# A change to a kernel

A Trainium2 kernel in raw Bass. Each change is traced through the code before it is run; then its result is given, and at the end why.

## The inputs

The reference program's inputs, by name, type and shape:

~~~text
x: float32 [1, 128, 128]
ctx_1024: float32 [1, 2048, 128]
mask_Bx1x1xS2_if1: int32 [1, 1, 1, 2048]
L0_xattn_w_sim: float32 [384]
L0_xattn_b_sim: float32 [1]
L0_xattn_W_qv: float32 [512, 128]
L0_xattn_b_qv: float32 [128]
L0_attn_Wq: float32 [128, 128]
L0_attn_bq: float32 [128]
L0_attn_Wk: float32 [128, 128]
L0_attn_bk: float32 [128]
L0_attn_Wv: float32 [128, 128]
L0_attn_bv: float32 [128]
L0_attn_Wo: float32 [128, 128]
L0_attn_bo: float32 [128]
L0_ffn_q_w: float32 [128, 128]
L0_ffn_q_b: float32 [128]
L0_ffn_k_w: float32 [128, 64]
L0_ffn_k_b: float32 [64]
L0_ffn_v_w: float32 [128, 64]
L0_ffn_v_b: float32 [64]
L0_ffn_o_w: float32 [128, 128]
L0_ffn_o_b: float32 [128]
L0_ffn_router_w: float32 [128, 8]
L0_ffn_router_b: float32 [8]
L0_ffn_w1: float32 [8, 128, 256]
L0_ffn_b1: float32 [8, 256]
L0_ffn_w2: float32 [8, 256, 128]
L0_ffn_b2: float32 [8, 128]
L1_xattn_Wq: float32 [128, 128]
L1_xattn_bq: float32 [128]
L1_xattn_Wk: float32 [128, 128]
L1_xattn_bk: float32 [128]
L1_xattn_Wv: float32 [128, 128]
L1_xattn_bv: float32 [128]
L1_xattn_Wo: float32 [128, 128]
L1_xattn_bo: float32 [128]
L1_attn_qkv_weight: float32 [384, 128]
L1_attn_proj_weight: float32 [128, 128]
L1_attn_proj_bias: float32 [128]
L1_ffn_q_nw: float32 [255, 128]
L1_ffn_q_nb: float32 [255]
L1_ffn_q_w1: float32 [256, 128, 16]
L1_ffn_q_b1: float32 [256, 16]
L1_ffn_q_w2: float32 [256, 16, 128]
L1_ffn_q_b2: float32 [256, 128]
L1_ffn_k_nw: float32 [255, 128]
L1_ffn_k_nb: float32 [255]
L1_ffn_k_w1: float32 [256, 128, 16]
L1_ffn_k_b1: float32 [256, 16]
L1_ffn_k_w2: float32 [256, 16, 128]
L1_ffn_k_b2: float32 [256, 128]
L1_ffn_v_nw: float32 [255, 128]
L1_ffn_v_nb: float32 [255]
L1_ffn_v_w1: float32 [256, 128, 16]
L1_ffn_v_b1: float32 [256, 16]
L1_ffn_v_w2: float32 [256, 16, 128]
L1_ffn_v_b2: float32 [256, 128]
L1_ffn_f_nw: float32 [255, 128]
L1_ffn_f_nb: float32 [255]
L1_ffn_f_w1: float32 [256, 128, 16]
L1_ffn_f_b1: float32 [256, 16]
L1_ffn_f_w2: float32 [256, 16, 128]
L1_ffn_f_b2: float32 [256, 128]
L2_xattn_W_q: float32 [128, 128]
L2_xattn_W_k: float32 [128, 128]
L2_xattn_W_v: float32 [128, 128]
L2_xattn_W_o: float32 [128, 128]
L2_xattn_b_o: float32 [128]
L2_attn_Wqkv: float32 [384, 128]
L2_attn_Wout: float32 [128, 128]
L2_attn_Wpos: float32 [16, 4]
L2_attn_coeffs: float32 [4, 101]
L2_ffn_ln1_scale: float32 [128]
L2_ffn_ln1_bias: float32 [128]
L2_ffn_w_qkv: float32 [128, 384]
L2_ffn_b_qkv: float32 [384]
L2_ffn_w_attnproj: float32 [128, 128]
L2_ffn_b_attnproj: float32 [128]
L2_ffn_ln2_scale: float32 [128]
L2_ffn_ln2_bias: float32 [128]
L2_ffn_w_gate: float32 [128, 8]
L2_ffn_b_gate: float32 [8]
L2_ffn_w_fc: float32 [8, 128, 512]
L2_ffn_b_fc: float32 [8, 512]
L2_ffn_w_fcproj: float32 [8, 512, 128]
L2_ffn_b_fcproj: float32 [8, 128]
L3_xattn_w_kv: float32 [128, 2048]
L3_xattn_w_q: float32 [128, 1024]
L3_xattn_w_out1: float32 [1024, 128]
L3_xattn_w_out2: float32 [128, 128]
L3_xattn_gamma: float32 [128]
L3_attn_Wq: float32 [128, 128]
L3_attn_Wk: float32 [128, 128]
L3_attn_Wv: float32 [128, 128]
L3_attn_Wm1: float32 [32, 128]
L3_attn_bm1: float32 [32]
L3_attn_Wm2: float32 [16, 32]
L3_attn_bm2: float32 [16]
L3_attn_Wproj: float32 [128, 128]
L3_attn_Wfc: float32 [512, 128]
L3_attn_Wcp: float32 [128, 512]
L3_ffn_conf_w: float32 [8, 128]
L3_ffn_conf_b: float32 [8]
L3_ffn_gate_w: float32 [8, 512, 128]
L3_ffn_up_w: float32 [8, 512, 128]
L3_ffn_down_w: float32 [8, 128, 512]
L3_ffn_wealth: float32 [8]
~~~

## The kernel

This version passes the check below. Parts that the changes do not touch are left out, as marked.

~~~python
from contextlib import ExitStack
import numpy as np
import concourse.bass as bass
from concourse import mybir
F32 = mybir.dt.float32
BF16 = mybir.dt.bfloat16
F32R = mybir.dt.float32r
I32 = mybir.dt.int32
ALU = mybir.AluOpType
ACT = mybir.ActivationFunctionType
AX = mybir.AxisListType
P = 128
CTX = 2048
KT_N = CTX // P
BANK = 512
NB = CTX // BANK
H = 16
# ... lines 18 to 20 left out
DEPTH = 8
# ... lines 22 to 65 left out
STAGES = ("l0x", "l0a", "l0f", "l1x", "l1a", "l1f", "l2x", "l2a", "l2f", "l3x", "l3a", "l3f")
# ... lines 67 to 70 left out
        self.sem, self.order, self.value, self.taken = sem, [], {}, 0
    def plan(self, *names):
        for n in names:
            assert n not in self.value, n
            self.order.append(n)
            self.value[n] = len(self.order)
    def at(self, name):
        return self.value[name]
    def now(self, name):
        assert self.order[self.taken] == name, (self.order[self.taken], name)
        self.taken += 1
        return 1
def build(nc, dram, out, scratch):
    ctx = ExitStack()
    with ctx:
# ... lines 86 to 89 left out
        ps = ctx.enter_context(nc.psum_tensor("banks", [P, 8, BANK], F32))
# ... lines 91 to 100 left out
        probs = sb("probs", [P, 2, CTX])
        probsT_at = -(-nc.sbuf_base // 32) * 32
        probsT = sb("probsT", [P, 4, BANK])
        xs = sb("xs", [P, 2, P])
        xb = sb("xb", [P, P])
        xn = sb("xn", [P, P])
        xnT = sb("xnT", [P, P])
        tA = sb("tA", [P, P])
        tB = sb("tB", [P, P])
        tC = sb("tC", [P, P])
        tD = sb("tD", [P, P])
        tE = sb("tE", [P, P])
        tF = sb("tF", [P, P])
        tG = sb("tG", [P, P])
        st = sb("st", [P, 6])
        mv = sb("mv", [P, 4])
        half = sb("half", [P, 2])
        one = sb("one", [P, P])
# ... lines 119 to 147 left out
        at = {}
# ... lines 149 to 187 left out
        T, V, A, G = (Steps(sem(n)) for n in ("tensor_steps", "vector_steps", "scalar_steps", "gpsimd_steps"))
        PS, PU, PV, PX = (Steps(sem(n)) for n in ("peak_scores", "turned_scores", "weighed_units", "turned_shifts"))
        VM, VL, VQ, VO = (Steps(sem(n)) for n in ("peaks_found", "quad_peaks", "shifts_placed", "quads_taken"))
        GX, AP_ = (Steps(sem(n)) for n in ("shifts_split", "units_weighted"))
# ... lines 192 to 200 left out
        def vl(dve, ins):
            linked["v"] += 1
            ins.then_inc(v_link, 1)
            dve.wait_ge(v_link, linked["v"])
# ... lines 205 to 218 left out
        def mm(o, lhsT, rhs, start=True, stop=True):
            return nc.tensor.matmul(o, lhsT, rhs, start=start, stop=stop)
# ... lines 221 to 224 left out
        x_at = {n: i % 2 for i, n in enumerate(STAGES)}
# ... lines 226 to 236 left out
        def load(name, dst, src):
            load_n[name] = load_n.get(name, 0) + 16
            nc.sync.dma_start(dst, src).then_inc(loads[name], 16)
# ... lines 240 to 244 left out
            load("first", tiles["first"][:, :], dram["first"])
# ... lines 246 to 277 left out
        def keep(n, bank):
            for _ in range(n):
                mm(ps[:, bank, 0:P], identb[:, :], identb[:, :])
# ... lines 281 to 285 left out
        def norm_vector(dve, tag, src, eps=EPS):
            vl(dve, nc.vector.bn_stats(st[:, :], src))
            vl(dve, nc.vector.bn_aggr(mv[:, 0:2], st[:, :]))
            nc.vector.tensor_scalar(mv[:, 2:3], mv[:, 1:2], eps, None, ALU.add).then_inc(V.sem, V.now(tag + ".var"))
            dve.wait_ge(G.sem, G.at(tag + ".rstd"))
            nc.vector.tensor_scalar(xn[:, :], src, mv[:, 0:1], mv[:, 3:4], ALU.subtract,
                                    ALU.mult).then_inc(V.sem, V.now(tag + ".xn"))
        def norm_gpsimd(pool, tag):
            pool.wait_ge(V.sem, V.at(tag + ".var"))
            nc.gpsimd.tensor_tensor(mv[:, 3:4], mv[:, 2:3], half[:, 0:1], ALU.pow).then_inc(G.sem, G.now(tag + ".rstd"))
        def turn_plan(tag):
            T.plan(tag + ".turned")
            V.plan(tag + ".T")
        def turn_tensor(pe, tag, src, ready, bank=7, n=P):
            pe.wait_ge(V.sem, V.at(ready))
            tr(ps[0:n, bank, 0:P], src, P).then_inc(T.sem, T.now(tag + ".turned"))
        def turn_vector(dve, tag, dst, bank=7, n=P):
            dve.wait_ge(T.sem, T.at(tag + ".turned"))
            nc.vector.tensor_copy(dst[0:n, :], ps[0:n, bank, 0:P]).then_inc(V.sem, V.now(tag + ".T"))
# ... lines 305 to 314 left out
        def end_vector(dve, tag, src, base, ready):
            dve.wait_ge(T.sem, T.at(ready))
            nc.vector.tensor_tensor(xs[:, 1 - x_at[tag], :], src, base, ALU.add).then_inc(V.sem, V.now(tag + ".x"))
# ... lines 318 to 392 left out
        def evacuate(eng, tag, g, c):
# ... lines 394 to 396 left out
            if c < SCALAR_TURNS:
                nc.scalar.copy(probsT[:, c, :], ps[:, 5 + c % 2, :]).then_inc(A.sem, A.now((tag, "e", g, c)))
            else:
                nc.vector.tensor_copy(probsT[:, c, :], ps[:, 5 + c % 2, :]).then_inc(V.sem, V.now((tag, "e", g, c)))
        def ctx_vector(dve, tag, nh, scale, between=None):
            def largest(h):
# ... lines 403 to 407 left out
                nc.vector.tensor_scalar(nmax[:, h:h + 1], small[:, 4:5], scale, None, ALU.mult).then_inc(
# ... lines 409 to 417 left out
        def ctx_scalar(act, tag, nh, scale):
            for g in range(nh):
# ... lines 420 to 422 left out
                for b in QUARTERS:
                    nc.scalar.activation(probs[:, g % 2, b * BANK:(b + 1) * BANK], ring(g, b), ACT.Exp,
                                         bias=nmax[:, g:g + 1], scale=scale,
# ... lines 426 to 442 left out
        def heads_tensor(pe, tag, base, q, k, wv):
# ... lines 444 to 447 left out
            mm(ps[:, 6, 0:P], xnT[:, :], wv).then_inc(T.sem, T.now(tag + ".v"))
# ... lines 449 to 453 left out
        def self_tensor(pe, tag, first=None):
# ... lines 455 to 487 left out
        def self_vector(dve, tag, scale):
            for g in range(4):
# ... lines 490 to 492 left out
                if g % 2:
                    vl(dve, nc.vector.tensor_reduce(m4, s, AX.X, ALU.max))
                    nc.vector.tensor_scalar(m4, m4, -scale, None, ALU.mult).then_inc(V.sem, V.now((tag, "sub", g)))
# ... lines 496 to 504 left out
            nc.vector.tensor_copy(probs[:, 1, 0:BANK], U).then_inc(V.sem, V.now(tag + ".gathered"))
            dve.wait_ge(T.sem, T.at(tag + ".fold"))
            vl(dve, nc.vector.reciprocal(tA[:, :], ps[:, 5, 0:P]))
            nc.vector.tensor_tensor(tB[:, :], ps[:, 4, 0:P], tA[:, :], ALU.mult).then_inc(V.sem, V.now(tag + ".o"))
        def self_scalar(act, tag, scale):
            for g in range(4):
                act.wait_ge(V.sem, V.at((tag, "sub", g)))
                p = probs[:, 1, g * BANK:(g + 1) * BANK]
                if g % 2:
                    for j in range(4):
                        h = 4 * g + j
                        m = nc.scalar.activation(probs[:, 1, h * P:(h + 1) * P], ps[:, g, j * P:(j + 1) * P], ACT.Exp,
                                                 scale=scale, bias=nmax[:, h:h + 1])
# ... lines 518 to 520 left out
            for g in (1, 3):
                act.wait_ge(T.sem, T.at((tag, "t", g)))
                nc.scalar.copy(probsT[:, g, :], ps[:, 4 + g % 2, :]).then_inc(A.sem, A.now((tag, "e", g)))
        def queries_scalar(act, tag, which, scale=1.0):
            act.wait_ge(T.sem, T.at(tag + ".q"))
            if which is None:
                nc.scalar.activation(probs[:, 0, 0:BANK], ps[:, 4, :], ACT.Copy, scale=scale).then_inc(
# ... lines 528 to 530 left out
            for t in range(4):
                m = nc.scalar.activation(qT4[:, t, :], ps[:, 4, t * P:(t + 1) * P], ACT.Identity,
                                         bias=spread_bias[:, which, t:t + 1])
# ... lines 534 to 540 left out
            vl(dve, nc.vector.tensor_tensor(small2[:, :], small2[:, :], at["before"], ALU.mult))
# ... lines 542 to 582 left out
        def moe_scalar(act, tag, func, bias):
            for g in range(tag_groups[tag]):
# ... lines 585 to 590 left out
                else:
                    if g >= 2:
                        act.wait_ge(T.sem, T.at((tag, "o", g - 2)))
                    for j in range(4):
                        m = nc.scalar.activation(probs[:, 1, o + j * P:o + (j + 1) * P], ps[:, g % 2, j * P:(j + 1) * P],
                                                 func, bias=bias[:, 4 * g + j:4 * g + j + 1])
# ... lines 597 to 647 left out
        def l0x():
# ... lines 649 to 670 left out
            def _(pe):
# ... lines 672 to 695 left out
                mm(ps[:, 0, 128:129], tC[0:1, :], one[0:1, 0:1]).then_inc(T.sem, T.now("l0x.batt"))
# ... lines 697 to 701 left out
                mm(ps[:, 5, 0:P], tB[:, :], ident).then_inc(T.sem, T.now("l0x.rd"))
# ... lines 703 to 746 left out
            def _(act):
                act.wait_ge(G.sem, G.at("const"))
                for t in range(4):
                    nc.scalar.copy(keys_r["l1x"][96:128, t, :].rearrange("p (a b) -> p a b", b=P),
                                   bc(one[96:128, :], 1, [32, KT_N, P])).then_inc(A.sem, A.now(("shown", t)))
# ... lines 752 to 756 left out
            def _(pool):
# ... lines 758 to 803 left out
                m.then_inc(G.sem, G.now("wide"))
        def l0a():
# ... lines 806 to 821 left out
            def _(pe):
# ... lines 823 to 830 left out
                mm(ps[:, 5, 300:301], one[96:97, :], seen[96:97, 1:2]).then_inc(T.sem, T.now("mask.any"))
# ... lines 832 to 838 left out
                mm(ps[:, 0, 0:P], tB[:, :], tC[:, :]).then_inc(T.sem, T.now("l0a.kv"))
# ... lines 840 to 842 left out
                pe.wait_ge(V.sem, V.at("l0a.kv"))
                mm(ps[:, 4, 0:P], tD[:, :], tE[:, :]).then_inc(T.sem, T.now("l0a.c"))
                keep(4, 6)
                pe.wait_ge(V.sem, V.at("l0a.c"))
                mm(ps[:, 6, 0:P], tF[:, :], at["w_l0a_o"]).then_inc(T.sem, T.now("l0a.y"))
            def rotate(dve, src, bias, dst, name):
# ... lines 849 to 855 left out
                nc.vector.tensor_tensor(dst[:, :], dst[:, :], tF[:, :], ALU.add).then_inc(V.sem, V.now(name))
                dve.wait_ge(V.sem, V.at(name))
            @on("dve")
            def _(dve):
# ... lines 860 to 865 left out
                nc.vector.tensor_tensor(tC[:, :], ps[:, 4, 0:P], at["l0a_bv"], ALU.add).then_inc(V.sem, V.now("l0a.v"))
# ... lines 867 to 876 left out
                dve.wait_ge(T.sem, T.at("l0a.kv"))
                nc.vector.scalar_tensor_tensor(tD[:, :], ps[:, 0, 0:P], 1.0 / np.sqrt(8.0), at["bm8"], ALU.mult,
                                               ALU.mult).then_inc(V.sem, V.now("l0a.kv"))
                keys_vector(dve, "l1x", at["l1x_bk"], 2, 2, shared)
                dve.wait_ge(T.sem, T.at("l0a.c"))
                nc.vector.tensor_copy(tF[:, :], ps[:, 4, 0:P]).then_inc(V.sem, V.now("l0a.c"))
# ... lines 883 to 892 left out
        def l0f():
# ... lines 894 to 911 left out
            def _(pe):
                pe.wait_ge(G.sem, G.at("wide"))
# ... lines 914 to 925 left out
                mm(ps[:, 7, 0:P], tB[:, :], at["w_l0f_o"]).then_inc(T.sem, T.now("l0f.mla"))
# ... lines 927 to 934 left out
            def _(dve):
# ... lines 936 to 951 left out
                nc.vector.tensor_tensor(tC[:, :], ps[:, 7, 0:P], at["l0f_ob"], ALU.add).then_inc(V.sem, V.now("l0f.mla"))
# ... lines 953 to 985 left out
        def route_gpsimd(pool, tag):
            s = small4
            pool.wait_ge(V.sem, V.at(tag + ".rmax"))
            nc.gpsimd.tensor_tensor(s[:, 0:8], euler[:, :], s[:, 0:8], ALU.pow).then_inc(G.sem, G.now(tag + ".rexp"))
        def mix_vector(dve, tag, comb, base, biases=True):
# ... lines 991 to 996 left out
            for e in range(E):
                last = e == E - 1
                dst = xs[:, 1 - x_at[tag], :] if last else (tE, tF)[e % 2][:, :]
# ... lines 1000 to 1006 left out
        def keys_tensor(pe, tag, wk, b, bank):
            mm(ps[:, bank, :], wk, ctxT[:, b * BANK:(b + 1) * BANK]).then_inc(T.sem, T.now((tag, "kp", b)))
# ... lines 1009 to 1035 left out
        def value_scalar(act, tag, b, bank):
            act.wait_ge(T.sem, T.at((tag, "vp", b)))
            o = values_t[:, 4 * b * VW:4 * (b + 1) * VW].rearrange("p (u w) -> p u w", w=PW)
            nc.scalar.copy(o[:, :, 0:16], ps[:, bank, :].rearrange("p (u w) -> p u w", w=16)).then_inc(
# ... lines 1040 to 1043 left out
        def key_scalar(act, b):
# ... lines 1045 to 1047 left out
            nc.scalar.copy(keysT[:, c], ps[:, KEY_BANKS[b], :]).then_inc(A.sem, A.now(("l2x", "k", b)))
# ... lines 1049 to 1061 left out
        def cross(tag, before, w, scale, masked, q_bias, v_bias, o_bias, pack):
# ... lines 1063 to 1103 left out
            def _(pe):
# ... lines 1105 to 1227 left out
                mm(ps[:, 3, 0:P], tB[:, :], w("o")).then_inc(T.sem, T.now(tag + ".y"))
# ... lines 1229 to 1291 left out
            def _(act):
# ... lines 1293 to 1312 left out
                for u in range(last):
# ... lines 1314 to 1316 left out
                    nc.scalar.activation(probs[:, u % 8 // 4, u % 4 * BANK:(u % 4 + 1) * BANK], ps[:, 4 + u % 3, :], ACT.Exp,
                                         scale=seen[:, 0:1] if masked else scale).then_inc(AP_.sem, AP_.now((tag, u)))
# ... lines 1319 to 1337 left out
        def l1a():
# ... lines 1339 to 1350 left out
            def _(pe):
# ... lines 1352 to 1358 left out
                mm(ps[:, 2, 0:P], xnT[:, :], w[:, 2 * P:3 * P]).then_inc(T.sem, T.now("l1a.qkv"))
# ... lines 1360 to 1362 left out
                mm(ps[:, 4, 0:P], tB[:, :], one[:, :]).then_inc(T.sem, T.now("l1a.kv"))
                keep(7, 7)
                pe.wait_ge(V.sem, V.at("l1a.kv"))
                mm(ps[:, 5, 0:P], tA[:, :], tD[:, :])
                mm(ps[:, 6, 0:P], tA[:, :], tE[:, :]).then_inc(T.sem, T.now("l1a.num"))
# ... lines 1368 to 1373 left out
            def _(dve):
# ... lines 1375 to 1379 left out
                nc.vector.tensor_scalar(tC[:, :], ps[:, 2, 0:P], 0.0, None, ALU.max).then_inc(V.sem, V.now("l1a.qkv"))
                dve.wait_ge(T.sem, T.at("l1a.kv"))
                nc.vector.tensor_tensor(tD[:, :], ps[:, 3, 0:P], at["bm4"], ALU.mult)
                nc.vector.tensor_tensor(tE[:, :], ps[:, 4, 0:P], at["bm4"], ALU.mult).then_inc(V.sem, V.now("l1a.kv"))
# ... lines 1384 to 1386 left out
                nc.vector.tensor_tensor(tF[:, :], ps[:, 5, 0:P], tF[:, :], ALU.mult).then_inc(V.sem, V.now("l1a.o"))
# ... lines 1388 to 1514 left out
        def walk_vector(dve, first, count, name, place=0):
# ... lines 1516 to 1524 left out
            for d in range(1, DEPTH):
                w = 2 ** d
                dst = paths[:, 0:count, :] if d == DEPTH - 1 else \
# ... lines 1528 to 1540 left out
            if first:
                nc.vector.tensor_scalar(leaf_no[:, 4 + first:4 + first + count], at_leaf, 2.0, None, ALU.mult).then_inc(
                    V.sem, V.now(name + ".even"))
                nc.vector.tensor_scalar(leaf_no[:, 8 + first:8 + first + count], at_leaf, 2.0, 1.0, ALU.mult, ALU.add)
            nc.vector.tensor_copy(leaf_no[:, first:first + count], at_leaf).then_inc(V.sem, V.now(name))
        def logits(j):
            return ps[:, 1 + j, 0:NODES]
        def l1f():
# ... lines 1549 to 1572 left out
            turn_plan("l1f.y")
# ... lines 1574 to 1581 left out
            def _(pe):
# ... lines 1583 to 1588 left out
                turn_tensor(pe, "l1f.xh", tA[:, :], "l1f.xh")
                loaded(pe, "node")
                pe.wait_ge(V.sem, V.at("l1f.xh.T"))
                mm(logits(0), xnT[:, :], nodew[:, 0:NODES]).then_inc(T.sem, T.now("l1f.nodeq"))
                for j in range(1, 3):
                    m = mm(logits(j), xnT[:, :], nodew[:, j * NODES:(j + 1) * NODES])
# ... lines 1595 to 1598 left out
                mm(ps[:, 0, 0:P], tC[:, :], tD[:, :]).then_inc(T.sem, T.now("l1f.s"))
                keep(14, 2)
                pe.wait_ge(A.sem, A.at("l1f.p"))
                tr(ps[:, 7, 0:P], tF[:, :]).then_inc(T.sem, T.now("l1f.p.turned"))
                tree_tensor(pe, "v")
                pe.wait_ge(V.sem, V.at("l1f.v"))
                mm(ps[:, 1, 0:P], tG[:, :], tE[:, :]).then_inc(T.sem, T.now("l1f.av"))
                keep(6, 2)
                turn_tensor(pe, "l1f.y", tB[:, :], "l1f.y", 7)
                keep(6, 2)
                pe.wait_ge(V.sem, V.at("l1f.y.T"))
                mm(logits(0), xnT[:, :], nodew[:, 3 * NODES:4 * NODES]).then_inc(T.sem, T.now("l1f.nodef"))
# ... lines 1611 to 1614 left out
            def _(dve):
                dve.wait_ge(V.sem, V.at("l1a.x"))
                norm_vector(dve, "l1f", xs[:, x_at[tag], :])
                dve.wait_ge(V.sem, V.at("l1f.xn"))
                vl(dve, nc.vector.bn_stats(st[:, :], xn[:, :]))
                vl(dve, nc.vector.bn_aggr(mv[:, 0:2], st[:, :]))
                nc.vector.tensor_scalar(mv[:, 2:3], mv[:, 1:2], P / (P - 1.0), None,
                                        ALU.mult).then_inc(V.sem, V.now("l1f.sd"))
                dve.wait_ge(G.sem, G.at("l1f.sd"))
                nc.vector.tensor_scalar(mv[:, 2:3], mv[:, 3:4], 1e-5, None, ALU.add).then_inc(V.sem, V.now("l1f.xx"))
                dve.wait_ge(G.sem, G.at("l1f.xx"))
                nc.vector.tensor_scalar(tA[:, :], xn[:, :], mv[:, 0:1], mv[:, 3:4], ALU.subtract,
                                        ALU.mult).then_inc(V.sem, V.now("l1f.xh"))
                turn_vector(dve, "l1f.xh", xnT)
# ... lines 1629 to 1634 left out
                for n in "qk":
                    tree_hidden(dve, n, tA[:, :])
                    tree_products(dve, n)
                tree_hidden(dve, "v", tA[:, :])
                dve.wait_ge(T.sem, T.at("l1f.s"))
                vl(dve, nc.vector.tensor_reduce(s[:, 0:1], ps[:, 0, 0:P], AX.X, ALU.max))
                nc.vector.tensor_scalar(s[:, 1:2], s[:, 0:1], -1.0 / np.sqrt(float(P)), None,
# ... lines 1642 to 1644 left out
                turn_vector(dve, "l1f.p", tG, 7)
                dve.wait_ge(A.sem, A.at("l1f.p"))
                vl(dve, nc.vector.reciprocal(s[:, 3:4], s[:, 2:3]))
                dve.wait_ge(T.sem, T.at(("o", "v")))
                nc.vector.tensor_tensor(tE[:, :], ps[:, 6, 0:P], tree_bias("v"), ALU.add).then_inc(
                    V.sem, V.now("l1f.v"))
                dve.wait_ge(T.sem, T.at("l1f.av"))
                nc.vector.scalar_tensor_tensor(tB[:, :], ps[:, 1, 0:P], s[:, 3:4], tA[:, :], ALU.mult,
                                               ALU.add).then_inc(V.sem, V.now("l1f.y"))
                turn_vector(dve, "l1f.y", xnT, 7)
                vl(dve, nc.vector.tensor_tensor(xb[:, :], xs[:, x_at[tag], :], tB[:, :], ALU.add))
                dve.wait_ge(T.sem, T.at("l1f.nodef"))
                walk_vector(dve, 3, 1, "l1f.pathf")
                tree_hidden(dve, "f", tB[:, :], True)
                loaded(dve, "leaf2_f")
                vl(dve, nc.vector.tensor_tensor(xb[:, :], xb[:, :], tree_bias("f"), ALU.add))
                dve.wait_ge(A.sem, A.at(("hf", "f")))
                tree_chain(dve, "f", xb[:, :])
                end_vector(dve, tag, ps[:, 7, 0:P], xb[:, :], ("o", "f"))
            @on("act")
            def _(act):
                tree_scalar(act, "q", 8, LW)
                act.wait_ge(T.sem, T.at(("o", "q")))
                nc.scalar.copy(tC[:, :], ps[:, 4, 0:P]).then_inc(A.sem, A.now("l1f.q"))
                tree_scalar(act, "k", 4, LW)
                act.wait_ge(T.sem, T.at(("o", "k")))
                nc.scalar.copy(tD[:, :], ps[:, 5, 0:P]).then_inc(A.sem, A.now("l1f.k"))
                tree_scalar(act, "v", CHAIN, CHAIN + 2)
                act.wait_ge(V.sem, V.at("l1f.m"))
                nc.scalar.activation(tF[:, :], ps[:, 0, 0:P], ACT.Exp, bias=s[:, 1:2], scale=float(1.0 / np.sqrt(P)),
# ... lines 1675 to 1679 left out
            def _(pool):
                norm_gpsimd(pool, "l1f")
                pool.wait_ge(V.sem, V.at("l1f.sd"))
                nc.gpsimd.tensor_tensor(mv[:, 3:4], mv[:, 2:3], half[:, 1:2], ALU.pow).then_inc(G.sem, G.now("l1f.sd"))
                pool.wait_ge(V.sem, V.at("l1f.xx"))
                nc.gpsimd.tensor_tensor(mv[:, 3:4], mv[:, 2:3], half[:, 0:1], ALU.pow).then_inc(G.sem, G.now("l1f.xx"))
# ... lines 1686 to 1698 left out
        def l2a():
# ... lines 1700 to 1709 left out
            def _(pe):
                loaded(pe, "bias")
                def bias(g):
                    mm(ps[:, g, :], at["flip"], biases[:, g * BANK:(g + 1) * BANK], True, False)
                bias(0)
                bias(1)
# ... lines 1716 to 1719 left out
                bias(2)
                bias(3)
                self_tensor(pe, tag, True)
                pe.wait_ge(V.sem, V.at("l2a.o"))
                mm(ps[:, 7, 0:P], tB[:, :], at["w_b.l2a_o"]).then_inc(T.sem, T.now("l2a.y"))
            @on("dve")
            def _(dve):
# ... lines 1727 to 1735 left out
                end_vector(dve, tag, ps[:, 7, 0:P], xs[:, x_at[tag], :], "l2a.y")
            @on("act")
            def _(act):
                queries_scalar(act, tag, None, float(8 ** -0.5))
# ... lines 1740 to 1747 left out
        def l2f():
# ... lines 1749 to 1754 left out
            turn_plan("l2f1.h")
# ... lines 1756 to 1763 left out
            turn_plan("l2f2.h")
# ... lines 1765 to 1775 left out
            def _(pe):
# ... lines 1777 to 1787 left out
                turn_tensor(pe, "l2f1.h", tA[:, :], "l2f1.h", 3)
# ... lines 1789 to 1795 left out
                mm(ps[:, 7, 0:P], tB[:, :], at["w_b.l2f_p"]).then_inc(T.sem, T.now("l2f.ap"))
# ... lines 1797 to 1799 left out
                turn_tensor(pe, "l2f2.h", tB[:, :], "l2f2.h", 6)
                keep(6, 0)
                pe.wait_ge(V.sem, V.at("l2f2.h.T"))
                mm(ps[:, 7, 0:E], xnT[:, :], at["w_b.l2f_g"]).then_inc(T.sem, T.now("l2f.route"))
# ... lines 1804 to 1807 left out
                moe_tensor(pe, tag, at["w_l2f.w1"], None, at["w_l2f.w2"], xnT[:, :], 4, rank)
                pe.wait_ge(V.sem, V.at("l2f.eo"))
                for e in range(E):
                    pe.wait_ge(V.sem, V.at(("l2f.perm", e)))
                    m = mm(ps[:, 6, 0:P], perm[:, e * P:(e + 1) * P], probs[:, 0, e * P:(e + 1) * P], e == 0, e == E - 1)
                m.then_inc(T.sem, T.now("l2f.y"))
            def affine(dve, ready, name, dst, scale, bias):
                dve.wait_ge(V.sem, V.at(ready))
                vl(dve, nc.vector.tensor_tensor(dst[:, :], xn[:, :], scale, ALU.mult))
                nc.vector.tensor_tensor(dst[:, :], dst[:, :], bias, ALU.add).then_inc(V.sem, V.now(name))
            @on("dve")
            def _(dve):
                dve.wait_ge(V.sem, V.at("l2a.x"))
                norm_vector(dve, "l2f", xs[:, x_at[tag], :])
                dve.wait_ge(V.sem, V.at("l2f.xn"))
                vl(dve, nc.vector.tensor_copy(tE[:, :], xn[:, :]))
                norm_vector(dve, "l2f1", tE[:, :])
                nc.vector.tensor_tensor(xb[:, :], tE[:, :], at["l2f_ap"], ALU.add)
                affine(dve, "l2f1.xn", "l2f1.h", tA, at["ln1_s"], at["ln1_b"])
                turn_vector(dve, "l2f1.h", xnT, 3)
# ... lines 1828 to 1835 left out
                self_vector(dve, tag, float(8 ** -0.5))
                dve.wait_ge(T.sem, T.at("l2f.ap"))
                nc.vector.tensor_tensor(tG[:, :], ps[:, 7, 0:P], xb[:, :], ALU.add).then_inc(V.sem, V.now("l2f.x1"))
                dve.wait_ge(V.sem, V.at("l2f.x1"))
                norm_vector(dve, "l2f2", tG[:, :])
                nc.vector.tensor_tensor(xb[:, :], xs[:, x_at[tag], :], tG[:, :], ALU.add)
                affine(dve, "l2f2.xn", "l2f2.h", tB, at["ln2_s"], at["ln2_b"])
                turn_vector(dve, "l2f2.h", xnT, 6)
# ... lines 1844 to 1854 left out
                nc.vector.tensor_tensor(probs[:, 0, 0:BANK], ps[:, 4, :], b2rows[:, 0:BANK], ALU.add)
                nc.vector.tensor_tensor(probs[:, 0, BANK:2 * BANK], ps[:, 5, :], b2rows[:, BANK:],
                                        ALU.add).then_inc(V.sem, V.now("l2f.eo"))
                end_vector(dve, tag, ps[:, 6, 0:P], xb[:, :], "l2f.y")
            @on("act")
            def _(act):
                act.wait_ge(T.sem, T.at("l3x.vo"))
                w4 = w_vo.rearrange("p (c s n) -> p c s n", s=2, n=P)
                for i in range(2):
                    m = nc.scalar.copy(w4[:, :, i, :], ps[:, 4 + 2 * i:6 + 2 * i, :].rearrange("p a (b n) -> p (a b) n", n=P))
                m.then_inc(A.sem, A.now("l3x.vo"))
                queries_scalar(act, tag, 2)
                self_scalar(act, tag, float(8 ** -0.5))
# ... lines 1868 to 1880 left out
        def l3x():
# ... lines 1882 to 1886 left out
            G.plan("l3a.wide")
# ... lines 1888 to 1925 left out
            turn_plan("l3x.1")
# ... lines 1927 to 1949 left out
            def high(act, k):
                act.wait_ge(T.sem, T.at(("l3x.qk", k)))
                for i in range(2):
                    m = nc.scalar.copy(of_group(query_r[:, :], k, i), queries(k, i))
# ... lines 1954 to 1970 left out
            def _(pe):
# ... lines 1972 to 1975 left out
                for k in range(3):
                    for c in range(*groups[k]):
                        m = mm(product(c), at["w_b.l3x_q"][:, c * P:(c + 1) * P], xnT[:, :])
# ... lines 1979 to 1986 left out
                def score(h, b):
                    hi, lo = query_r[:, h * P:(h + 1) * P], query_lo[:, h * P:(h + 1) * P]
                    c = slice(b * BANK, (b + 1) * BANK)
# ... lines 1990 to 1992 left out
                def scores(h, half):
                    if h:
                        pe.wait_ge(A.sem, A.at((tag, "x", h - 1, half)))
                    for b in (2 * half, 2 * half + 1):
                        m = score(h, b)
                    m.then_inc(T.sem, T.now((tag, "s", h, half)))
                def turn(g, c):
# ... lines 2000 to 2005 left out
                    for j in range(4):
                        m = tr(ps[:, 4 + c % 2, j * P:(j + 1) * P], probs[:, g % 2, (4 * c + j) * P:(4 * c + j + 1) * P])
# ... lines 2008 to 2059 left out
                turn_tensor(pe, "l3x.1", tA[:, :], "l3x.1", 4)
                keep(6, 0)
                pe.wait_ge(V.sem, V.at("l3x.1.T"))
                mm(ps[:, 5, 0:P], tB[:, :], at["w_b.l3x_o2"]).then_inc(T.sem, T.now("l3x.2"))
            @on("dve")
            def _(dve):
# ... lines 2066 to 2076 left out
                def largest(h, half):
                    dve.wait_ge(T.sem, T.at((tag, "s", h, half)))
                    return nc.vector.tensor_reduce(small[:, half:half + 1], ps[:, 2 * half:2 * half + 2, :], AX.XY, ALU.max)
# ... lines 2080 to 2091 left out
                def add(p):
                    two = slice(2 * p, 2 * p + 2)
                    vl(dve, nc.vector.tensor_tensor(small3[:, two], wsum[:, 0, two], wsum[:, 1, two], ALU.add))
                    vl(dve, nc.vector.reciprocal(small2[:, two], small3[:, two]))
                    for i in range(2):
# ... lines 2097 to 2099 left out
                        if g:
                            dve.wait_ge(V.sem, V.at((tag, "a", g - 1)))
                            m = nc.vector.scalar_tensor_tensor(tF[:, :], o, small2[:, g:g + 1], tF[:, :], ALU.mult, ALU.add)
                        else:
                            m = nc.vector.tensor_scalar(tF[:, :], o, small2[:, g:g + 1], None, ALU.mult)
# ... lines 2105 to 2127 left out
                nc.vector.tensor_scalar(tA[:, :], tF[:, :], 0.0, None, ALU.max).then_inc(V.sem, V.now("l3x.1"))
                turn_vector(dve, "l3x.1", tB, 4)
                dve.wait_ge(T.sem, T.at("l3x.2"))
                nc.vector.tensor_copy(tC[:, :], ps[:, 5, 0:P]).then_inc(V.sem, V.now("l3x.2"))
                dve.wait_ge(V.sem, V.at("l3x.2"))
                norm_vector(dve, "l3xo", tC[:, :])
                dve.wait_ge(V.sem, V.at("l3xo.xn"))
                vl(dve, nc.vector.tensor_tensor(tD[:, :], xn[:, :], at["l3x_g"], ALU.mult))
                nc.vector.tensor_tensor(xs[:, 1 - x_at[tag], :], tD[:, :], xs[:, x_at[tag], :], ALU.add).then_inc(
                    V.sem, V.now("l3x.x"))
            @on("act")
            def _(act):
# ... lines 2140 to 2142 left out
                def weight(g, half):
                    if half == 0:
# ... lines 2145 to 2147 left out
                    o = half * 2 * BANK
                    nc.scalar.activation(probs[:, g % 2, o:o + 2 * BANK],
                                         ps[:, 2 * half:2 * half + 2, :].rearrange("p a b -> p (a b)"), ACT.Exp,
                                         bias=nmax[:, g:g + 1], scale=0.125,
                                         accum_out=wsum[:, half, g:g + 1]).then_inc(A.sem, A.now((tag, "x", g, half)))
                def evict(g, c):
# ... lines 2154 to 2156 left out
                    nc.scalar.copy(sides(g, c, weights_hi), ps[:, 4 + c % 2, :].rearrange(
                        "p (a b) -> p a b", a=4)).then_inc(A.sem, A.now((tag, "e", g, c)))
                weight(0, 0)
                weight(0, 1)
                high(act, 2)
                for g in range(H):
                    evict(g, 0)
                    evict(g, 1)
                    if g % 2 or g == 0:
                        evict(g, 2)
                        evict(g, 3)
                        if g + 1 < H:
                            weight(g + 1, 0)
                            weight(g + 1, 1)
                    else:
                        weight(g + 1, 0)
                        evict(g, 2)
                        evict(g, 3)
                        weight(g + 1, 1)
            @on("pool")
            def _(pool):
                norm_gpsimd(pool, tag)
                loaded(pool, "w_c")
                pool.wait_ge(V.sem, V.at(("l3x.q", 0)))
                for name, dst in (("k", keysT[:, 0:8 * P]), ("q", shared[:, 8 * P:])):
                    nc.gpsimd.tensor_copy(dst.rearrange("p (a b) -> p a b", b=8), bc(at["w_c." + name], 2, [P, P, 8]))
                for h in range(H):
                    m = nc.gpsimd.tensor_copy(
                        keysT[:, 8 * P + 64 * h:8 * P + 64 * h + 64].rearrange("p (a b) -> p a b", a=8),
                        bc(at["w_c.v"][:, 8 * h:8 * h + 8], 1, [P, 8, 8]))
                m.then_inc(G.sem, G.now("l3a.wide"))
                norm_gpsimd(pool, "l3xo")
        def l3a():
            tag = "l3a"
# ... lines 2191 to 2211 stand in the diff
            n8 = 8 * P
# ... lines 2213 to 2219 stand in the diff
                pe.wait_ge(V.sem, V.at("l3x.x"))
                keep(18, 0)
                pe.wait_ge(V.sem, V.at("l3a.var"))
                keep(11, 0)
                start_tensor(pe, tag)
                keep(6, 0)
                pe.wait_ge(V.sem, V.at("l3a.xn.T"))
# ... lines 2227 to 2266 stand in the diff
                dve.wait_ge(V.sem, V.at("l3x.x"))
                start_vector(dve, tag, None)
                dve.wait_ge(T.sem, T.at("l3a.m1"))
                nc.vector.tensor_scalar(tA[0:32, :], ps[0:32, 6, 0:P], at["l3a_bm1"][0:32, :], 0.0, ALU.add,
                                        ALU.max).then_inc(V.sem, V.now("l3a.m1"))
                nc.vector.tensor_scalar(s[0:H, 0:1], at["l3a_bm2"][0:H, :], -1.0, None,
                                        ALU.mult).then_inc(V.sem, V.now("l3a.nb"))
# ... lines 2274 to 2326 stand in the diff
            T.plan("l3f.conf")
            V.plan("l3f.conf")
            A.plan("l3f.conf")
            V.plan("l3f.bm")
            A.plan("l3f.w")
            V.plan(*((tag, "g", g) for g in range(tag_groups[tag])), "l3f.comb")
            moe_plan(tag)
            V.plan("l3f.x")
            s = small4
            @on("pe")
            def _(pe):
                keep(16, 1)
                start_tensor(pe, tag)
                pe.wait_ge(V.sem, V.at("l3f.xn.T"))
                mm(ps[:, 7, 0:E], xnT[:, :], at["w_c.conf"]).then_inc(T.sem, T.now("l3f.conf"))
                loaded(pe, "w_l3f")
                loaded(pe, "w_l3d")
                moe_tensor(pe, tag, at["w_l3f.gate"], at["w_l3f.up"], at["w_l3d.down"], xnT[:, :], 4)
            @on("dve")
            def _(dve):
                dve.wait_ge(V.sem, V.at("l3a.x"))
                start_vector(dve, tag, None)
                dve.wait_ge(T.sem, T.at("l3f.conf"))
                nc.vector.tensor_tensor(s[:, 0:8], ps[:, 7, 0:E], at["conf_b"], ALU.add).then_inc(V.sem, V.now("l3f.conf"))
                dve.wait_ge(A.sem, A.at("l3f.conf"))
                vl(dve, nc.vector.tensor_scalar(s[:, 8:16], s[:, 8:16], 1.0, None, ALU.add))
                vl(dve, nc.vector.reciprocal(s[:, 8:16], s[:, 8:16]))
                vl(dve, nc.vector.tensor_tensor(s[:, 16:24], s[:, 8:16], at["wealth"], ALU.mult))
                nc.vector.tensor_reduce(s[:, 40:41], s[:, 16:24], AX.X, ALU.max, negate=True).then_inc(V.sem, V.now("l3f.bm"))
                gate_vector(dve, tag, 0)
                gate_vector(dve, tag, 1)
                top2(dve, s[:, 16:24], s[:, 24:32])
# ... lines 2359 to 2363 left out
                vl(dve, nc.vector.reciprocal(s[:, 42:43], s[:, 41:42]))
# ... lines 2365 to 2367 left out
                mix_vector(dve, tag, s[:, 48:56], xs[:, x_at[tag], :], False)
            @on("act")
            def _(act):
                act.wait_ge(V.sem, V.at("l3f.conf"))
                nc.scalar.activation(s[:, 8:16], s[:, 0:8], ACT.Exp, scale=-1.0).then_inc(A.sem, A.now("l3f.conf"))
                act.wait_ge(V.sem, V.at("l3f.bm"))
                nc.scalar.activation(s[:, 0:8], s[:, 16:24], ACT.Exp, bias=s[:, 40:41]).then_inc(A.sem, A.now("l3f.w"))
# ... lines 2375 to 2385 left out
        qT4 = probs[:, 0, 0:BANK].rearrange("p (t n) -> p t n", n=P)
        kT4 = probs[:, 0, BANK:2 * BANK].rearrange("p (t n) -> p t n", n=P)
        WIDE = P + 24
        wide_q, wide_k = (sbq[:, i * WIDE:(i + 1) * WIDE] for i in range(2))
# ... lines 2390 to 2394 left out
        cross("l1x", "l0f.x", lambda n: at["w_l1x_" + n], float(1.0 / np.sqrt(P)), True, at["l1x_bq"], at["l1x_bv"],
# ... lines 2396 to 2398 left out
        cross("l2x", "l1f.x", lambda n: at["w_b.l2x_" + n], float(1.0 / np.sqrt(8.0)), False, None, None,
# ... lines 2400 to 2406 left out
        def _(sp):
            sp.wait_ge(V.sem, V.at("l3f.x"))
            nc.sync.dma_start(out, xs[:, 1 - x_at["l3f"], :]).then_inc(stored, 16)
# ... lines 2410 to 2431 left out
def constants():
    i = np.arange(P)
    f = np.float32
# ... lines 2435 to 2447 left out
    c["before"] = np.tile((e[None, :] < e[:, None]).reshape(1, E * E), (P, 1))
# ... lines 2449 to 2464 left out
    return {name: np.concatenate([c[n].astype(f).reshape(P, w) for n, w in pack], axis=1)
            for name, pack in (("first", FIRST), ("const", CONST))}
def packed(inputs):
# ... lines 2468 to 2478 left out
        return np.ascontiguousarray(np.concatenate(got, axis=1))
# ... lines 2480 to 2483 left out
        return np.concatenate([m, np.zeros_like(m)], axis=2).reshape(-1, P)
# ... lines 2485 to 2521 left out
    d["w_c"] = side([a["L3_attn_Wq"].T, a["L3_attn_Wk"].T, a["L3_attn_Wv"].T, a["L3_attn_Wm1"].T,
# ... lines 2523 to 2544 left out
~~~

## The check

Each version is built for the chip and then run in the instruction-level simulator with its race detector on. The run must end, and the outputs must be finite and agree with the reference within bounds. A version can fail by a data race, a semaphore race, a deadlock, NaN or inf, wrong values, a read of memory that it has not written, or a refusal by the build. The simulator fills memory that was never written with NaN and refuses most reads of bytes that still belong to an earlier tile. The race detector takes semaphore waits and drains, with what follows from them, as order. Queue order serves between TensorE's matmuls and transposes, except in the row-tile case below; on another engine it does not order a compute instruction's write after an earlier compute instruction's read, whatever the distance. It also counts as data races, when nothing orders them, two engines on one PSUM bank and 32-partition quadrant, reads included; two matmuls from different row tiles of one tiling mode into one bank and quadrant; and two Pool instructions in which different Q7 cores both read or both write the same 16 partitions, the cores being counted from each operand's start partition. A wait on an engine's compute instruction covers its earlier compute instructions. Most reads of SBUF or PSUM bytes last written under another tensor's name are refused, padding included.

## Change 1, to the kernel above

~~~diff
--- before.py
+++ after.py
@@ -2191,21 +2191,18 @@
             V.plan("l3a.var", "l3a.xn")
             turn_plan("l3a.xn")
             T.plan("l3a.m1")
-            V.plan("l3a.m1")
-            T.plan("l3a.z", "l3a.kvq")
-            V.plan("l3a.nb")
-            A.plan("l3a.z", "l3a.k", "l3a.q")
-            V.plan("l3a.s", "l3a.kv")
-            T.plan("l3a.s")
-            V.plan(("l3a.st", 0), ("l3a.st", 1))
+            V.plan("l3a.m1", "l3a.nb")
+            T.plan(("l3a.k", 0), "l3a.z", ("l3a.v", 0), ("l3a.q", 0), ("l3a.s", 0), ("l3a.s", 1), ("l3a.k", 1),
+                   ("l3a.v", 1), ("l3a.q", 1))
+            A.plan("l3a.z", ("l3a.k", 0), ("l3a.d", 0), ("l3a.d", 1), ("l3a.q", 0), ("l3a.k", 1), ("l3a.q", 1),
+                   ("l3a.fc", 0), ("l3a.fc", 1))
+            V.plan("l3a.s", ("l3a.st", 0), ("l3a.st", 1))
             T.plan("l3a.y")
             V.plan("l3a.y")
-            T.plan("l3a.p")
-            V.plan("l3a.ss")
-            V.plan("l3a.yn")
-            turn_plan("l3a.yn")
-            T.plan("l3a.fc")
-            V.plan("l3a.fc")
+            T.plan("l3a.pT", "l3a.p")
+            V.plan("l3a.pT")
+            T.plan(("l3a.fc", 0), ("l3a.fc", 1))
+            V.plan(("l3a.fc", 0), ("l3a.fc", 1))
             T.plan("l3a.cp")
             V.plan("l3a.x")
             s = small4
@@ -2213,7 +2210,7 @@
             kx, qx, st8, dx = (probs[:, 0, 0:n8], probs[:, 0, n8:], probs[:, 1, 0:n8], probs[:, 1, n8:])
             ux = sbq[:, 0:n8]
             wide_k, wide_v, wide_q = keysT[:, 0:n8], keysT[:, n8:], shared[:, n8:]
-            G.plan("l3a.rstd", "l3a.sel", "l3a.rs")
+            G.plan("l3a.rstd", "l3a.sel")
             @on("pe")
             def _(pe):
                 keep(40, 0)
@@ -2227,40 +2224,47 @@
                 loaded(pe, "w_c")
                 pe.wait_ge(G.sem, G.at("l3a.wide"))
                 mm(ps[0:32, 6, 0:P], at["w_c.m1"], xnT[:, :]).then_inc(T.sem, T.now("l3a.m1"))
-                for j in range(8):
-                    o, b = (j % 4) * P, j // 4
-                    mm(ps[:, b, o:o + P], wide_k[:, j * P:(j + 1) * P], xnT[:, :])
-                    mm(ps[:, 2 + b, o:o + P], wide_v[:, j * P:(j + 1) * P], xnT[:, :])
-                    m = mm(ps[:, 4 + b, o:o + P], wide_q[:, j * P:(j + 1) * P], xnT[:, :])
-                    if j == 1:
-                        pe.wait_ge(V.sem, V.at("l3a.m1"))
-                        mm(ps[0:H, 7, 0:P], at["w_c.m2"][0:32, :], tA[0:32, :]).then_inc(T.sem, T.now("l3a.z"))
-                m.then_inc(T.sem, T.now("l3a.kvq"))
+                def project(h, first, wide, name):
+                    for j in range(4 * h, 4 * h + 4):
+                        m = mm(ps[:, first + h, (j % 4) * P:(j % 4 + 1) * P], wide[:, j * P:(j + 1) * P], xnT[:, :])
+                    m.then_inc(T.sem, T.now((name, h)))
+                project(0, 0, wide_k, "l3a.k")
+                pe.wait_ge(V.sem, V.at("l3a.m1"))
+                mm(ps[0:H, 7, 0:P], at["w_c.m2"][0:32, :], tA[0:32, :]).then_inc(T.sem, T.now("l3a.z"))
+                project(0, 2, wide_v, "l3a.v")
+                project(0, 4, wide_q, "l3a.q")
                 pe.wait_ge(V.sem, V.at("l3a.s"))
                 pe.wait_ge(G.sem, G.at("l3a.sel"))
                 for j in range(8):
                     m = mm(ps[:, 6 + j // 4, (j % 4) * P:(j % 4 + 1) * P],
                            probsT[0:H, j // 4, (j % 4) * P:(j % 4 + 1) * P], tC[0:H, :])
-                m.then_inc(T.sem, T.now("l3a.s"))
-                pe.wait_ge(A.sem, A.at("l3a.k"))
-                keep(92, 1)
+                    if j % 4 == 3:
+                        m.then_inc(T.sem, T.now(("l3a.s", j // 4)))
+                project(1, 0, wide_k, "l3a.k")
+                project(1, 2, wide_v, "l3a.v")
+                project(1, 4, wide_q, "l3a.q")
                 for j in range(8):
+                    if j == 4:
+                        pe.wait_ge(A.sem, A.at(("l3a.k", 1)))
+                        keep(30, 1)
                     if j % 4 == 0:
                         pe.wait_ge(V.sem, V.at(("l3a.st", j // 4)))
                     m = mm(ps[:, 0, 0:P], at["gather"][:, 112 - 16 * j:240 - 16 * j], st8[:, j * P:(j + 1) * P], j == 0, j == 7)
                 m.then_inc(T.sem, T.now("l3a.y"))
+                keep(4, 1)
                 pe.wait_ge(V.sem, V.at("l3a.y"))
+                mm(ps[:, 5, 0:P], at["w_c.p"], tB[:, :]).then_inc(T.sem, T.now("l3a.pT"))
                 mm(ps[:, 4, 0:P], tB[:, :], at["w_c.p"]).then_inc(T.sem, T.now("l3a.p"))
-                keep(14, 1)
-                turn_tensor(pe, "l3a.yn", tE[:, :], "l3a.yn", 5)
-                pe.wait_ge(V.sem, V.at("l3a.yn.T"))
+                keep(4, 1)
+                pe.wait_ge(V.sem, V.at("l3a.pT"))
                 for c in range(4):
-                    m = mm(ps[:, 6, c * P:(c + 1) * P], at["w_c.fc"][:, c * P:(c + 1) * P], tF[:, :])
-                m.then_inc(T.sem, T.now("l3a.fc"))
-                keep(11, 1)
-                pe.wait_ge(V.sem, V.at("l3a.fc"))
+                    m = mm(ps[:, 6 + c // 2, c % 2 * P:(c % 2 + 1) * P], at["w_c.fc"][:, c * P:(c + 1) * P], tF[:, :])
+                    if c % 2:
+                        m.then_inc(T.sem, T.now(("l3a.fc", c // 2)))
+                keep(8, 1)
                 for c in range(4):
-                    m = mm(ps[:, 7, 0:P], probs[:, 0, c * P:(c + 1) * P], at["w_c.cp"][:, c * P:(c + 1) * P], c == 0, c == 3)
+                    pe.wait_ge(V.sem, V.at(("l3a.fc", c // 2)))
+                    m = mm(ps[:, 3, 0:P], probs[:, 0, c * P:(c + 1) * P], at["w_c.cp"][:, c * P:(c + 1) * P], c == 0, c == 3)
                 m.then_inc(T.sem, T.now("l3a.cp"))
             @on("dve")
             def _(dve):
@@ -2274,53 +2278,64 @@
                 dve.wait_ge(A.sem, A.at("l3a.z"))
                 vl(dve, nc.vector.tensor_scalar(tD[0:H, :], tB[0:H, :], 1.0, None, ALU.add))
                 nc.vector.reciprocal(tC[0:H, :], tD[0:H, :]).then_inc(V.sem, V.now("l3a.s"))
-                dve.wait_ge(A.sem, A.at("l3a.k"))
-                kv = ps[:, 2:4, :].rearrange("p a b -> p (a b)")
-                sp8 = ps[:, 6:8, :].rearrange("p a b -> p (a b)")
-                nc.vector.tensor_tensor(ux, kx, kv, ALU.mult).then_inc(V.sem, V.now("l3a.kv"))
-                dve.wait_ge(V.sem, V.at("l3a.kv"))
-                dve.wait_ge(T.sem, T.at("l3a.s"))
-                nc.vector.tensor_tensor(ux, ux, sp8, ALU.mult)
-                vl(dve, nc.vector.tensor_scalar(dx, sp8, -1.0, 1.0, ALU.mult, ALU.add))
-                vl(dve, nc.vector.memset(dx.rearrange("p (j t) -> p j t", t=P)[:, :, 0:1], 0.0))
-                vl(dve, nc.vector.tensor_tensor_scan(st8, dx, ux, 0.0, ALU.mult, ALU.add))
-                dve.wait_ge(A.sem, A.at("l3a.q"))
-                for i in range(2):
-                    c = slice(i * BANK, (i + 1) * BANK)
-                    nc.vector.tensor_tensor(st8[:, c], st8[:, c], qx[:, c], ALU.mult).then_inc(V.sem, V.now(("l3a.st", i)))
+                for h in range(2):
+                    c = slice(h * BANK, (h + 1) * BANK)
+                    dve.wait_ge(A.sem, A.at(("l3a.k", h)))
+                    dve.wait_ge(T.sem, T.at(("l3a.v", h)))
+                    vl(dve, nc.vector.tensor_tensor(ux[:, c], kx[:, c], ps[:, 2 + h, :], ALU.mult))
+                    dve.wait_ge(T.sem, T.at(("l3a.s", h)))
+                    nc.vector.tensor_tensor(ux[:, c], ux[:, c], ps[:, 6 + h, :], ALU.mult)
+                    dve.wait_ge(A.sem, A.at(("l3a.d", h)))
+                    vl(dve, nc.vector.memset(dx[:, c].rearrange("p (j t) -> p j t", t=P)[:, :, 0:1], 0.0))
+                    vl(dve, nc.vector.tensor_tensor_scan(st8[:, c], dx[:, c], ux[:, c], 0.0, ALU.mult, ALU.add))
+                    dve.wait_ge(A.sem, A.at(("l3a.q", h)))
+                    nc.vector.tensor_tensor(st8[:, c], st8[:, c], qx[:, c], ALU.mult).then_inc(V.sem, V.now(("l3a.st", h)))
                 dve.wait_ge(T.sem, T.at("l3a.y"))
                 nc.vector.tensor_copy(tB[:, :], ps[:, 0, 0:P]).then_inc(V.sem, V.now("l3a.y"))
+                dve.wait_ge(T.sem, T.at("l3a.pT"))
+                nc.vector.tensor_copy(tF[:, :], ps[:, 5, 0:P]).then_inc(V.sem, V.now("l3a.pT"))
                 dve.wait_ge(T.sem, T.at("l3a.p"))
                 vl(dve, nc.vector.tensor_copy(tC[:, :], ps[:, 4, 0:P]))
                 vl(dve, nc.vector.tensor_tensor_reduce(tD[:, :], tC[:, :], tC[:, :], 1.0, 0.0, ALU.mult, ALU.add, s[:, 1:2]))
-                nc.vector.tensor_scalar(mv[:, 2:3], s[:, 1:2], 1.0 / P, float(np.finfo(np.float32).eps), ALU.mult,
-                                        ALU.add).then_inc(V.sem, V.now("l3a.ss"))
-                dve.wait_ge(G.sem, G.at("l3a.rs"))
-                nc.vector.tensor_scalar(tE[:, :], tC[:, :], mv[:, 3:4], None, ALU.mult).then_inc(V.sem, V.now("l3a.yn"))
-                nc.vector.tensor_tensor(xb[:, :], tC[:, :], xs[:, x_at[tag], :], ALU.add)
-                turn_vector(dve, "l3a.yn", tF, 5)
-                dve.wait_ge(T.sem, T.at("l3a.fc"))
-                vl(dve, nc.vector.tensor_scalar(probs[:, 0, BANK:2 * BANK], ps[:, 6, :], 0.0, None, ALU.max))
-                nc.vector.tensor_tensor(probs[:, 0, 0:BANK], probs[:, 0, BANK:2 * BANK], probs[:, 0, BANK:2 * BANK],
-                                        ALU.mult).then_inc(V.sem, V.now("l3a.fc"))
-                end_vector(dve, tag, ps[:, 7, 0:P], xb[:, :], "l3a.cp")
+                for h in range(2):
+                    dve.wait_ge(A.sem, A.at(("l3a.fc", h)))
+                    o = probs[:, 0, (2 * h + 4) * P:(2 * h + 6) * P]
+                    nc.vector.scalar_tensor_tensor(probs[:, 0, 2 * h * P:2 * (h + 1) * P], o, 0.0, o, ALU.max,
+                                                   ALU.mult).then_inc(V.sem, V.now(("l3a.fc", h)))
+                vl(dve, nc.vector.tensor_scalar(mv[:, 2:3], s[:, 1:2], 1.0 / P, float(np.finfo(np.float32).eps), ALU.mult,
+                                                ALU.add))
+                nc.vector.reciprocal(mv[:, 3:4], mv[:, 2:3])
+                vl(dve, nc.vector.tensor_tensor(xb[:, :], tC[:, :], xs[:, x_at[tag], :], ALU.add))
+                dve.wait_ge(T.sem, T.at("l3a.cp"))
+                nc.vector.scalar_tensor_tensor(xs[:, 1 - x_at[tag], :], ps[:, 3, 0:P], mv[:, 3:4], xb[:, :], ALU.mult,
+                                               ALU.add).then_inc(V.sem, V.now("l3a.x"))
             @on("act")
             def _(act):
                 act.wait_ge(T.sem, T.at("l3a.z"))
                 act.wait_ge(V.sem, V.at("l3a.nb"))
                 nc.scalar.activation(tB[0:H, :], ps[0:H, 7, 0:P], ACT.Exp, bias=s[0:H, 0:1],
                                      scale=-1.0).then_inc(A.sem, A.now("l3a.z"))
-                act.wait_ge(T.sem, T.at("l3a.kvq"))
-                nc.scalar.copy(kx, ps[:, 0:2, :].rearrange("p a b -> p (a b)")).then_inc(A.sem, A.now("l3a.k"))
-                nc.scalar.copy(qx, ps[:, 4:6, :].rearrange("p a b -> p (a b)")).then_inc(A.sem, A.now("l3a.q"))
+                def copy_half(dst, name, first, h):
+                    act.wait_ge(T.sem, T.at((name, h)))
+                    nc.scalar.copy(dst[:, h * BANK:(h + 1) * BANK], ps[:, first + h, :]).then_inc(A.sem, A.now((name, h)))
+                copy_half(kx, "l3a.k", 0, 0)
+                for h in range(2):
+                    act.wait_ge(T.sem, T.at(("l3a.s", h)))
+                    nc.scalar.activation(dx[:, h * BANK:(h + 1) * BANK], ps[:, 6 + h, :], ACT.Identity, bias=one[:, 0:1],
+                                         scale=-1.0).then_inc(A.sem, A.now(("l3a.d", h)))
+                copy_half(qx, "l3a.q", 4, 0)
+                copy_half(kx, "l3a.k", 0, 1)
+                copy_half(qx, "l3a.q", 4, 1)
+                for h in range(2):
+                    act.wait_ge(T.sem, T.at(("l3a.fc", h)))
+                    nc.scalar.copy(probs[:, 0, (2 * h + 4) * P:(2 * h + 6) * P], ps[:, 6 + h, 0:2 * P]).then_inc(
+                        A.sem, A.now(("l3a.fc", h)))
             @on("pool")
             def _(pool):
                 norm_gpsimd(pool, tag)
                 pool.wait_ge(V.sem, V.at("l3a.xn"))
                 nc.gpsimd.tensor_copy(probsT[0:H, 0:2, :].rearrange("p a (h n) -> p (a h) n", n=64),
                                       bc(ident[0:H, 0:H], 2, [H, H, 64])).then_inc(G.sem, G.now("l3a.sel"))
-                pool.wait_ge(V.sem, V.at("l3a.ss"))
-                nc.gpsimd.tensor_tensor(mv[:, 3:4], mv[:, 2:3], half[:, 0:1], ALU.pow).then_inc(G.sem, G.now("l3a.rs"))
         def l3f():
             tag = "l3f"
             start_plan(tag)
~~~

### Trace

1. The diff, hunk by hunk.
- Plans: T, V and A step lists for "l3a" are rewritten into halves; G loses "l3a.rs"; turn_plan("l3a.yn") goes.
- PE: `project` writes banks h, 2+h and 4+h; the "l3a.s" matmuls into banks 6 and 7 now signal per bank; half 1 is projected after them; y goes to bank 0, pT to bank 5, p to bank 4, fc to banks 6 and 7, cp to bank 3.
- DVE: a loop over h for ux, dx, st8; tF comes from bank 5; the ReLU square is a scalar_tensor_tensor; mv[:, 3:4] comes from a reciprocal; the final scalar_tensor_tensor reads bank 3.
- ACT: copies of k and q per half; dx is made from banks 6 and 7; copies of fc into probs[:, 0, 4P:8P].
- Pool: the last pow is removed.

2. Do the emitted steps follow the plans, since `now` asserts the order? T is emitted as m1, k0, z, v0, q0, s0, s1, k1, v1, q1, y, pT, p, fc0, fc1, cp, which is the planned order. A is emitted as z, k0, d0, d1, q0, k1, q1, fc0, fc1, also as planned. V ends s, st0, st1, y, pT, fc0, fc1, x, as planned. G has rstd and sel. No assert fires.

3. Is there a cycle of waits? PE's s matmuls need V "l3a.s", which needs A z, which needs T z; z precedes them on PE. ACT's d0 and d1 need T s0 and s1; q0 and k1 need T steps that PE issues with no further wait. PE's y needs st0 and st1, which need A q0 and q1 and T v0 and v1. At j == 4 PE waits for A k1, which needs only T k1. For the tail, T fc needs V pT, A fc needs T fc, V fc needs A fc, and cp needs V fc. No cycle appears.

4. Is the algebra kept? Formerly the square of relu(fc(r·p)) was taken, with r = (ss/P + eps)^-0.5 if half[:, 0:1] holds -0.5, as its use for rstd implies. Now max(o, 0)·o gives the unscaled square, and mv[:, 3:4] = 1/(ss/P + eps) = r² scales cp per token. `mm(ps[:, 5, 0:P], at["w_c.p"], tB)` is w_p.T @ tB, the transpose of tB.T @ w_p, so it replaces the turn. dx = 1 - s by Identity with bias one and scale -1. Each half holds four 128-column runs whose first dx is zeroed, so a separate scan per half equals the old one. The values agree.

5. SBUF order in the DVE loop, h = 0: ux[0:512] is written and waited by vl. The second multiply has no vl, but the following memset's vl wait covers it, as a wait on a compute instruction covers earlier compute instructions of the engine. The scan then reads ordered ux and dx; dx was written by ACT d0, waited for. st8 is written with vl before the in-place multiply. For h = 1 the columns are 512:1024. This closes.

6. PSUM banks 0 to 5. Bank 0 is read by ACT k0; PE writes y there after V st0, and DVE had waited for A k0. Bank 1 is read by ACT k1; keep(30, 1) follows PE's wait for A k1. Banks 2 and 3 are read by DVE after T v; cp into bank 3 follows V fc. Banks 4 and 5 are read by ACT q0 and q1, and pT and p come after V y, behind those waits. These are ordered.

7. Banks 6 and 7 before the s reads: m1 in bank 6 is read by DVE before V m1, z in bank 7 by ACT before A z; both precede V "l3a.s", on which PE waits. Ordered.

8. Banks 6 and 7 now have two readers where DVE alone read them before. DVE has
`dve.wait_ge(T.sem, T.at(("l3a.s", h)))` then `nc.vector.tensor_tensor(ux[:, c], ux[:, c], ps[:, 6 + h, :], ALU.mult)` and only then `dve.wait_ge(A.sem, A.at(("l3a.d", h)))`. ACT has `act.wait_ge(T.sem, T.at(("l3a.s", h)))` then an activation from `ps[:, 6 + h, :]`. Is one read ordered behind the other?

9. h = 1: before its read DVE waits for A ("l3a.k", 1). In A's order k1 stands after d0, d1 and q0, so ACT's read of bank 7 is finished. Bank 7 is ordered.

10. h = 0: before its read DVE has waited for A k0, T v0 and T s0. A's order is z, k0, d0, so k0 does not include d0; the wait for d0 comes after the multiply. From ACT's side, d0 waits only for T s0, which rests on V "l3a.s", a DVE step earlier than the multiply; ACT waits for no later V step. So DVE's read of bank 6, all 128 partitions, and ACT's read of the same bank are both released by one matmul step and nothing orders them. The Trainium skill's PSUM page says that a ScalarE read and a VectorE read of one bank and quadrant collide, reads against reads included, and the check counts this as a data race.

11. Remaining places. fc0 and fc1 into banks 6 and 7 follow V pT, past both readers. ACT's fc copies overwrite kx columns 512:1024, read earlier by DVE before st1, which is behind that same step. DVE's write of probs[:, 0, 0:512] follows its own read, which a vl covered. The reciprocal into mv[:, 3:4] is covered by the vl on xb. The operands are legal: only one PSUM input per DVE instruction, Pool touches none.

12. Weighing: the build orders, the waits and the values hold. One fault stands: the unordered DVE and ACT reads of bank 6 at h = 0, which lacks any ordering on every schedule. The forecast is a data race by PSUM bank conflict.

Verdict before the run: it fails with a data race (chance of passing: 4 in 100).

### Result

The version failed with a data race.

~~~text
PsumBankConflict: PSUM bank conflict (core 0): Activation READ(banks) and the earlier DVE READ(banks) both use PSUM bank 6, partitions 0-31, and nothing orders them: the earlier instruction is DVE instruction #755 and engine Activation is only synchronized with DVE instructions through #753.
Prior Instruction I-5452 : DVE TensorTensor wait:S[tensor_steps]>=309 out=[dt.float32@sbq_set:[[2048, 128], [1, 512]]] in=[dt.float32@sbq_set:[[2048, 128], [1, 512]], dt.float32@banks_set+3072:[[4096, 128], [1, 512]]] op=AluOpType.mult 
Current Instruction I-6459 : ACT Activation wait:S[tensor_steps]>=309 out=[dt.float32@probs_set+3072:[[4096, 128], [1, 512]]] in=[dt.float32@banks_set+3072:[[4096, 128], [1, 512]], dt.float32@one_set:[[128, 128], [1, 1]], -1, 0] func=ActivationFunctionType.Identity  update:S[scalar_steps]++1
~~~

## Trying a fix

Step 10 found this. Offset 3072 is bank 6, so h is 0; both instructions wait on `tensor_steps` 309, and Activation's synchronization through #753, apparently the reciprocal, stops short of DVE's #755. DVE must wait for `("l3a.d", h)` before its multiply.

~~~diff
--- before.py
+++ after.py
@@ -2285,6 +2285,6 @@
                     vl(dve, nc.vector.tensor_tensor(ux[:, c], kx[:, c], ps[:, 2 + h, :], ALU.mult))
                     dve.wait_ge(T.sem, T.at(("l3a.s", h)))
+                    dve.wait_ge(A.sem, A.at(("l3a.d", h)))
                     nc.vector.tensor_tensor(ux[:, c], ux[:, c], ps[:, 6 + h, :], ALU.mult)
-                    dve.wait_ge(A.sem, A.at(("l3a.d", h)))
                     vl(dve, nc.vector.memset(dx[:, c].rearrange("p (j t) -> p j t", t=P)[:, :, 0:1], 0.0))
                     vl(dve, nc.vector.tensor_tensor_scan(st8[:, c], dx[:, c], ux[:, c], 0.0, ALU.mult, ALU.add))
~~~

The multiply now follows ACT's completed read of the same bank in both halves. The moved wait still precedes the memset of dx, whose own wait still covers the multiply before the scan. ACT reaches `("l3a.d", h)` from tensor steps that need no later DVE step, so no cycle arises, and counts and values stay the same. The remaining risk is a second fault hidden by the first, perhaps in lines left out or in the numerical bounds. Chance of passing: 92 in 100.

The patched version passed the check.

The run confirms that moving the one wait suffices; the patched version was not run on a chip. The patch cures the fault: ACT's read of bank 6 completes before DVE's multiply starts. It gives up only the overlap of that multiply with ACT's activation, and keeps the split into halves. Another place would be ACT, waiting before its h = 0 activation alone for a new V step on the h = 0 multiply, at the cost of one more planned step. The same wait at h = 1 would deadlock, since DVE's h = 1 multiply needs A `("l3a.k", 1)`, which ACT issues after `("l3a.d", 1)`.

## Why change 1 failed

The deciding rule stands in the check and on the Trainium skill's PSUM page: two engines may not use one bank and quadrant at the same time, reads included. Before the change DVE alone read banks 6 and 7 at this stage and made dx from them itself, so no second reader had to be ordered.

A run on a chip would go wrong when the reads overlap: that page measured ScalarE-read against VectorE-read as raising `PSUM_COLLISION`, with mostly wrong data for colliding readers. This kernel on a chip: not run.

The trace in hindsight. Step 10 decided it, and the failing run bears it out. Step 9's clearing of bank 7 holds on recount. The pass of the patched version settles, for the simulator, the plan orders of step 2, the absence of a cycle in step 3, the agreement of the values in step 4 within the check's bounds, and the remaining banks and buffers of steps 5 to 7 and 11, since only the place of that one wait differs there. Step 4's exponent rested on a stated inference, as the line filling `half` is left out.

To carry over. When a change lets a second engine use a PSUM bank, check that in every 32-partition quadrant that both touch, one engine's access is ordered after the other's completed access, directly or through other waits as for bank 7, reads included; a shared wait on the producing matmul does not order two reads against each other.
